# Attention phase: rerouting and rescheduling the next batch's layernorm statistic sums through PSUM, across the PE and vector engine programs

A Trainium2 kernel in raw Bass, reviewed for correctness before it was run.

## The reference

~~~python
import numpy as np
import jax
import jax.numpy as jnp
def _softmax(x, axis=-1):
    return jax.nn.softmax(x, axis=axis)
def _gelu(x):
    return jax.nn.gelu(x, approximate=True)
def _silu(x):
    return jax.nn.silu(x)
def _sigmoid(x):
    return jax.nn.sigmoid(x)
def _layernorm(x, axis=-1, eps=1e-05):
    m = jnp.mean(x, axis=axis, keepdims=True)
    v = jnp.var(x, axis=axis, keepdims=True)
    return (x - m) / jnp.sqrt(v + eps)
def _scatter_add(tgt, idx, src, axis=0):
    return tgt.at[idx].add(src)
def _segment_sum(src, seg, n):
    return jax.ops.segment_sum(src, seg, n)
kernel_name = 'mk_flamingo_gated_d1_seqx_r2_2d80bf'
def setup_inputs(seed: int=0):
    np.random.seed(seed)
    _w = jnp.asarray
    def _rec_inputs():
        import jax
        import jax.numpy as jnp
        _rk = jax.random.key(seed)
        x = -0.0003929 + 0.9999 * jax.random.normal(jax.random.fold_in(_rk, 1), (16, 224, 2048), jnp.float32)
        _lenS = 224 - jax.random.randint(jax.random.fold_in(_rk, 7), (16,), 0, max(1, 224 // 4) + 1, jnp.int32)
        _lenS2 = 750 - jax.random.randint(jax.random.fold_in(_rk, 8), (16,), 0, max(1, 750 // 4) + 1, jnp.int32)
        _ctx_1024P = jax.random.normal(jax.random.fold_in(_rk, 11), (16, 16, 512), jnp.float32)
        _ctx_1024c = jax.random.dirichlet(jax.random.fold_in(_rk, 511), 0.3 * jnp.ones((16,), jnp.float32), (16, 750))
        _ctx_1024t = jnp.einsum('bsk,bkd->bsd', _ctx_1024c, _ctx_1024P)
        _ctx_1024t = _ctx_1024t * jax.lax.rsqrt(jnp.mean(jnp.square(_ctx_1024t)) + 1e-12) * 0.953939
        ctx_1024 = -1.39393e-06 + 0.999914 * (_ctx_1024t + 0.3 * jax.random.normal(jax.random.fold_in(_rk, 611), (16, 750, 512), jnp.float32))
        _validS = jnp.arange(224)[None, :] < _lenS[:, None]
        _validS2 = jnp.arange(750)[None, :] < _lenS2[:, None]
        _causal = jnp.tril(jnp.ones((224, 224), dtype=bool))
        mask_SxS2_ff0 = jnp.where(jnp.ones((224, 750), dtype=bool), 0.0, -1000000000.0).astype(jnp.float32)
        _g = jax.random.normal(jax.random.fold_in(_rk, 9001), (2, 1), jnp.float32)
        _g = jnp.sign(_g) * jnp.maximum(jnp.abs(_g), 1.0) + (_g == 0) * 1.0
        g_xattn = _g[0]
        g_ffn = _g[1]
        return (x, ctx_1024, mask_SxS2_ff0, g_xattn, g_ffn)
    x, ctx_1024, mask_SxS2_ff0, g_xattn, g_ffn = _rec_inputs()
    def _L0_xattn_setup():
        import math
        import jax, jax.numpy as jnp
        import numpy as np
        N_HEADS = 32
        N_KV_HEADS = 8
        N_REP = N_HEADS // N_KV_HEADS
        HEAD_DIM = 2048 // N_HEADS
        key = jax.random.key(seed)
        kq, kk, kv = jax.random.split(key, 3)
        B, S, T = (2, 1024, 1024)
        q = jax.random.normal(kq, (B, S, N_HEADS * HEAD_DIM), dtype=jnp.float32)
        k = jax.random.normal(kk, (B, T, N_KV_HEADS * HEAD_DIM), dtype=jnp.float32)
        v = jax.random.normal(kv, (B, T, N_KV_HEADS * HEAD_DIM), dtype=jnp.float32)
        mask = jnp.zeros((S, T), dtype=jnp.float32)
        return {'q': q, 'k': k, 'v': v, 'start_pos': 0, 'mask': mask}
    _L0_xattn_all = _L0_xattn_setup()
    _L0_xattn_in = {k: v for k, v in _L0_xattn_all.items() if k in ()}
    del _L0_xattn_all
    def _L0_ffn_setup():
        import jax, jax.numpy as jnp
        import numpy as np
        B, L, H, Dh, M = (4, 1024, 16, 128, 512)
        D = H * Dh
        key = jax.random.key(seed)
        kx, ku, kd, kp = jax.random.split(key, 4)
        x = jax.random.normal(kx, (B, L, D), dtype=jnp.float32)
        up = jax.random.normal(ku, (H, Dh, M), dtype=jnp.float32)
        down = jax.random.normal(kd, (H, M, Dh), dtype=jnp.float32)
        perm = jax.random.permutation(kp, D)
        return {'x': x, 'up': up, 'down': down, 'perm': perm}
    _L0_ffn_all = _L0_ffn_setup()
    _L0_ffn_in = {k: v for k, v in _L0_ffn_all.items() if k in ('up', 'down', 'perm')}
    del _L0_ffn_all
    return {'x': x, 'ctx_1024': ctx_1024, 'mask_SxS2_ff0': mask_SxS2_ff0, 'g_xattn': g_xattn, 'g_ffn': g_ffn, 'L0_ffn_up': _L0_ffn_in['up'], 'L0_ffn_down': _L0_ffn_in['down'], 'L0_ffn_perm': _L0_ffn_in['perm']}
def reference(x, ctx_1024, mask_SxS2_ff0, g_xattn, g_ffn, L0_ffn_up, L0_ffn_down, L0_ffn_perm):
    import jax
    import jax.numpy as jnp
    def _L0_xattn_ref(q, k, v, start_pos, mask):
        import math
        import jax, jax.numpy as jnp
        import numpy as np
        N_HEADS = 32
        N_KV_HEADS = 8
        N_REP = N_HEADS // N_KV_HEADS
        HEAD_DIM = 2048 // N_HEADS
        b, s, _ = q.shape
        t = k.shape[1]
        xq = q.reshape(b, s, N_KV_HEADS, N_REP, HEAD_DIM)
        xk = k.reshape(b, t, N_KV_HEADS, HEAD_DIM)
        xv = v.reshape(b, t, N_KV_HEADS, HEAD_DIM)
        scores = jnp.einsum('bsgrd,btgd->bgrst', xq, xk) / math.sqrt(HEAD_DIM)
        scores = scores + mask
        probs = jax.nn.softmax(scores.astype(jnp.float32), axis=-1).astype(q.dtype)
        out = jnp.einsum('bgrst,btgd->bsgrd', probs, xv)
        return out.reshape(b, s, N_HEADS * HEAD_DIM)
    def _L0_ffn_ref(x, up, down, perm):
        import jax, jax.numpy as jnp
        import numpy as np
        B, L, H, Dh, M = (4, 1024, 16, 128, 512)
        D = H * Dh
        b, l, Dm = x.shape
        h, d = (up.shape[0], up.shape[1])
        unperm = jnp.argsort(perm)
        t = x.reshape(b * l, Dm)
        t = t[:, perm]
        t = t.reshape(b * l, h, d)
        t = jnp.einsum('bhd,hdm->bhm', t, up)
        t = jax.nn.gelu(t, approximate=False)
        t = jnp.einsum('bhm,hmd->bhd', t, down)
        t = t.reshape(b * l, h * d)
        t = t[:, unperm]
        out = t.reshape(b, l, Dm)
        return out
    x = x + jnp.tanh(g_xattn[0]) * _L0_xattn_ref(_layernorm(x, axis=-1), ctx_1024, ctx_1024, 0, mask_SxS2_ff0)
    x = x + jnp.tanh(g_ffn[0]) * _L0_ffn_ref(_layernorm(x, axis=-1), L0_ffn_up, L0_ffn_down, L0_ffn_perm)
    return x
_drawn_inputs = setup_inputs
def setup_inputs(seed=0):
    import zlib
    import numpy as np
    out = dict(_drawn_inputs(seed))
    spreads = {'mask_SxS2_ff0': (0.0, 0.8)}
    factors = {}
    for name, (base, spread) in spreads.items():
        noise = np.random.default_rng([zlib.crc32(name.encode()), seed]).standard_normal(out[name].shape)
        drawn = base * np.exp(spread * noise) if base else spread * noise
        out[name] = jnp.asarray(drawn.astype(out[name].dtype))
    for name, factor in factors.items():
        out[name] = (out[name] * factor).astype(out[name].dtype)
    return out
~~~

## The kernel before

This version passed the check below.

Parts that the change does not touch are left out, as marked.

~~~python
from contextlib import ExitStack
import concourse.bass as bass
from concourse import mybir
F32 = mybir.dt.float32
F32R = mybir.dt.float32r
I32 = mybir.dt.int32
U32 = mybir.dt.uint32
ALU = mybir.AluOpType
ACT = mybir.ActivationFunctionType
AX_X = mybir.AxisListType.X
P = 128
B, SQ, D = 16, 224, 2048
T, C = 750, 512
NG, NR, DH = 8, 4, 64
ROWS = B * SQ
PJ = P // NR
NJ = SQ // PJ
NT, TT = 6, T // 6
NPAIR = NG // 2
PAIRS = B * NPAIR
CH = (4, 3)
QW = NJ * P
EPS = 1e-5
STEPS = 7
HALF = NT // 2
GROUPS = B * NG
TILES = GROUPS * NJ
PER_BATCH = NPAIR - 1
JS, JSTEP = 3, 2
NSTEPS = 8
H, M = 16, 512
MC = M // P
COLS, NC = 448, 8
SCALE = float(DH)
def await_(eng, semaphore, count):
    if not isinstance(count, int) or count > 0:
        eng.wait_ge(semaphore, count)
def exists(number, end):
    return not isinstance(number, int) or 0 <= number < end
def build(nc, x, ctx_in, mask, g_x, g_f, up, down, perm, out):
    x1t_dram = nc.dram_tensor("x1t_scratch", [D, ROWS], F32).ap()
    zt_dram = nc.dram_tensor("zt_scratch", [D, ROWS], F32).ap()
    stat_dram = nc.dram_tensor("stat_scratch", [2, ROWS], F32).ap()
    with ExitStack() as keep:
        consts = {
            "ident": keep.enter_context(nc.sbuf_tensor("ident", [P, P], F32)),
            "gate": keep.enter_context(nc.sbuf_tensor("gate", [P, 2], F32)),
# ... lines 48 to 51 left out
def attention(nc, x, ctx_in, mask, g_x, g_f, consts, x1t_dram, stat_dram):
# ... lines 53 to 58 left out
    with ExitStack() as es:
        def sb(name, shape, dt=F32):
            return es.enter_context(nc.sbuf_tensor(name, shape, dt))
        def ps(name, cols):
            return es.enter_context(nc.psum_tensor(name, [P, cols], F32))
        def sem(name):
            return es.enter_context(nc.semaphore(name))
# ... lines 66 to 86 left out
        stats = sb("stats", [P, B, NJ, NPAIR, 6])
        mean = sb("mean", [P, B * NJ])
        rstd = sb("rstd", [P, B * NJ])
        var = sb("var", [P, B * NJ])
        part = sb("part", [P, B * NJ])
        next_triples = sb("next_triples", [P, JS, 2, 3])
        next_part = sb("next_part", [P, JS])
        next_var = sb("next_var", [P, JS])
        power = sb("power", [P, B * NJ])
        same = sb("same", [P, P])
        ones = sb("ones", [P, 1])
        fold = sb("fold", [P, DH])
        s_ps = [ps(f"s_ps{i}", 1024) for i in range(2)]
        pt_ps = [ps(f"pt_ps{i}", 512) for i in range(2)]
        o_ps = ps("o_ps", 512)
        m_ps = ps("m_ps", 512)
        gates_in = sem("gates_in")
        mask_in = sem("mask_in")
        zeroed = sem("zeroed")
        marked = sem("marked")
        gated = sem("gated")
        folded = sem("folded")
        powered = sem("powered")
        stat_v = sem("stat_v")
        stat_taken = sem("stat_taken")
        stat_pe = sem("stat_pe")
        stat_done = sem("stat_done")
        next_stat = sem("next_stat")
        next_sum = sem("next_sum")
        next_rstd = sem("next_rstd")
        x_arrived = sem("x_arrived")
# ... lines 118 to 121 left out
        prep_filled = sem("prep_filled")
        prep_act = sem("prep_act")
        prep_dve = sem("prep_dve")
        scored = sem("scored")
# ... lines 126 to 152 left out
        def _(sp):
# ... lines 154 to 190 left out
            sp.wait_ge(x1_stored, 32 * PAIRS)
            sp.wait_ge(stat_v, 2 * STEPS)
            sp.wait_ge(stat_done, 2)
            for k, t in enumerate((mean, rstd)):
# ... lines 195 to 202 left out
        def all_periods(eng, period):
            def pair(u, stat=None):
                for gg in range(2):
                    period(u, gg, stat if gg == 0 else None)
# ... lines 207 to 219 left out
        def _(pool):
            pool.memset(ident[:, :], 0.0).then_inc(zeroed, 1)
            pool.memset(same[:, :], 0.0).then_inc(zeroed, 1)
            pool.memset(power[:, :], -0.5).then_inc(powered, 1)
            pool.memset(ones[:, :], 1.0).then_inc(powered, 1)
            pool.wait_ge(zeroed, 2)
            pool.affine_select(out=ident[:, :], in_=ident[:, :], compare_op=ALU.not_equal, fill=1.0,
                               base=0, pattern=[[-1, P]], channel_multiplier=1).then_inc(marked, 1)
            for k in range(2 * NR - 1):
                pool.wait_ge(marked, k + 1)
# ... lines 230 to 234 left out
            def reciprocal_deviation(k, n):
                pool.wait_ge(stat_v, STEPS * (k + 1))
                pool.tensor_tensor(rstd[:, 0:n], var[:, 0:n], power[:, 0:n], ALU.pow).then_inc(stat_done, 1)
            def next_deviation(b, m, k):
                pool.wait_ge(next_stat, k * NSTEPS + NSTEPS)
                pool.sem_inc(pool_passed, 1)
                pool.tensor_tensor(rstd[:, bass.ds(b * NJ + m, JS, JSTEP)], next_var[:, :],
                                   power[:, 0:JS], ALU.pow).then_inc(next_rstd, 1)
            def cut_context(g_no, slot):
                pool.wait_ge(ctx_arrived, ((g_no >> 3) + 1) * 16)
# ... lines 245 to 248 left out
                pool.tensor_tensor(k_split[slot][:, :, 0:2, :], src,
                                   ones[0:TT, :].unsqueeze(2).unsqueeze(3).to_broadcast([TT, NT, 2, DH]),
                                   ALU.mult).then_inc(k_cut, 1)
                pool.wait_ge(k_cut, g_no * 2 + 1)
                pool.sem_inc(pool_passed, 1)
                pool.tensor_tensor(k_split[slot][:, :, 2:4, :], src, k_split[slot][:, :, 0:2, :].bitcast(F32),
                                   ALU.subtract).then_inc(k_cut, 1)
            def cut_queries(g_no):
# ... lines 257 to 260 left out
                pool.sem_inc(pool_passed, 1)
                pool.tensor_tensor(xn[:, :, :], x_group(g_no), of_batch(mean, g_no), ALU.subtract).then_inc(q_cut, 1)
                pool.wait_ge(q_cut, g_no * 4 + 1)
                pool.sem_inc(pool_passed, 1)
                pool.tensor_tensor(xn[:, :, :], xn[:, :, :], of_batch(rstd, g_no), ALU.mult).then_inc(q_cut, 1)
                pool.wait_ge(q_cut, g_no * 4 + 2)
                pool.sem_inc(pool_passed, 1)
                pool.tensor_tensor(q_split[:, :, 0:DH], xn[:, :, :],
                                   ones[:, :].unsqueeze(2).to_broadcast([P, NJ, DH]), ALU.mult).then_inc(q_cut, 1)
                pool.wait_ge(q_cut, g_no * 4 + 3)
                pool.sem_inc(pool_passed, 1)
                pool.tensor_tensor(q_split[:, :, DH:2 * DH], xn[:, :, :], q_split[:, :, 0:DH].bitcast(F32),
                                   ALU.subtract).then_inc(q_cut, 1)
            def put_values(g_no, slot):
# ... lines 275 to 278 left out
                pool.tensor_tensor(values[slot][:, :, :], src,
                                   ones[0:TT, :].unsqueeze(2).to_broadcast([TT, NT, 2 * DH]),
                                   ALU.mult).then_inc(v_put, 1)
            def add_x(g_no, gg):
                pool.wait_ge(normed, g_no + 1)
# ... lines 284 to 287 left out
                pool.tensor_tensor(x1_pair[:, :, gg, :], att_n[gg][:, :, :], x_group(g_no),
                                   ALU.add).then_inc(added, 1)
            def period(u, gg, stat):
                g_no = u * 2 + gg
                if exists(g_no - 2, GROUPS):
# ... lines 293 to 297 left out
                if exists(g_no + 1, GROUPS):
                    put_values(g_no + 1, 1 - gg)
                if stat:
                    next_deviation(*stat)
            reciprocal_deviation(0, NJ)
            pool.wait_ge(stat_done, 1)
# ... lines 304 to 307 left out
            all_periods(pool, period)
            reciprocal_deviation(1, B * NJ)
        @block.tensor
        def _(pe):
            def sum_partitions(k, n):
                for step in range(2):
                    pe.wait_ge(stat_v, STEPS * k + (1, 6)[step])
                    if k == 0 and step == 0:
                        pe.wait_ge(marked, 2 * NR + 1)
                    if k == 1 and step == 0:
                        pe.wait_ge(xt_dve, PAIRS)
                    pe.matmul(m_ps[:, 0:n], same[:, :], part[:, 0:n], start=True, stop=True).then_inc(stat_pe, 1)
            def sum_next(u, k, step):
                pe.wait_ge(next_stat, k * NSTEPS + (2, 7)[step])
                pe.wait_ge(prep_act, (u * 2 + 1) * 4 + (2, 3)[step])
                pe.matmul(m_ps[:, 0:JS], same[:, :], next_part[:, :], start=True, stop=True).then_inc(next_sum, 1)
            def turn_keys(slot, col, t, part_no):
                src = k_split[slot][:, t, 2 * part_no:2 * part_no + 2, :].rearrange("p s d -> p (s d)")
                return pe.matmul(m_ps[:, col * (TT + 1):(col + 1) * (TT + 1)], src, ident_r[0:TT, 0:TT + 1],
                                 start=True, stop=True)
            def prep(g_no, slot, piece, free, count):
                if piece == 0:
                    pe.wait_ge(k_cut, g_no * 2 + 2)
                if piece == 3:
                    pe.wait_ge(q_cut, g_no * 4 + 4)
                await_(pe, free, count)
                if piece < 2:
                    for t in range(4):
                        last = turn_keys(slot, t, t, piece)
                elif piece == 2:
                    for k in range(4):
                        last = turn_keys(slot, k, 4 + k % 2, k // 2)
                else:
                    j0 = (0, CH[0])[piece - 3]
                    for j in range(CH[piece - 3]):
                        last = pe.matmul(m_ps[:, j * P:(j + 1) * P], q_split[:, j0 + j, :], ident_r[:, :],
                                         start=True, stop=True)
                last.then_inc(prep_filled, 1)
            def scores(g_no, slot, j):
                n = g_no * NJ + j
                buf = (slot * NJ + j) % 2
                if j == 0:
                    pe.wait_ge(prep_act, g_no * 4 + 3)
                    pe.wait_ge(prep_dve, g_no + 1)
                if j == CH[0]:
                    pe.wait_ge(prep_act, g_no * 4 + 4)
                await_(pe, masked, n - 1)
                q = qt[slot][:, j * P:(j + 1) * P]
                for c0, c1 in ((0, 512), (512, T)):
                    pe.matmul(s_ps[buf][:, c0:c1], q, kt[slot][:, 0, c0:c1], start=True, stop=False)
                    last = pe.matmul(s_ps[buf][:, c0:c1], q, kt[slot][:, 1, c0:c1], start=False, stop=True)
                last.then_inc(scored, 1)
            def turn_probs(n, buf):
                pe.wait_ge(expd, n + 1)
                for half in range(2):
                    await_(pe, lo_out[half], n)
                    for k in range(HALF):
                        t = half * HALF + k
                        last = pe.transpose(pt_ps[half][0:TT, k * P:(k + 1) * P],
                                            probs[buf][:, t * TT:(t + 1) * TT], ident[:, :])
                    last.then_inc(turned[half], 1)
            def weigh(g_no, slot, c, third):
                width = CH[c] * P
                if third == 0:
                    pe.wait_ge(lo_out[1], g_no * NJ + (CH[0], NJ)[c])
                    if c == 0:
                        pe.wait_ge(v_put, g_no + 1)
                        await_(pe, normed, g_no)
                    else:
                        pe.wait_ge(att_out, g_no * 2 + 1)
                for t in (2 * third, 2 * third + 1):
# ... lines 379 to 383 left out
            def fold_parts(g_no):
                pe.wait_ge(att_out, g_no * 2 + 2)
                pe.wait_ge(folded, 2)
                for j in range(NJ):
                    last = pe.matmul(o_ps[:, j * DH:(j + 1) * DH], att_t[:, j * P:(j + 1) * P], fold[:, :],
                                     start=True, stop=True)
                last.then_inc(summed, 1)
            def turn_x1(u, piece):
                if piece == 0:
                    pe.wait_ge(added, u * 2 + 2)
                for j in range(CH[piece]):
                    last = pe.transpose(m_ps[:, j * P:(j + 1) * P],
                                        x1_pair[:, (0, CH[0])[piece] + j, :, :].rearrange("p g d -> p (g d)"),
                                        ident[:, :])
                last.then_inc(xt_filled, 1)
            def period(u, gg, stat):
                g_no = u * 2 + gg
                nxt = exists(g_no + 1, GROUPS)
                nx = g_no + 1
                turn = gg == 1 and exists(u - 1, PAIRS)
                before = exists(g_no - 1, GROUPS)
                for j in range(NJ):
# ... lines 406 to 408 left out
                    if before and j in (1, 2):
                        weigh(g_no - 1, 1 - gg, 0, j)
                    if nxt and j == 0:
                        prep(nx, 1 - gg, 0, prep_act, nx * 4)
                    if nxt and j == 1:
                        prep(nx, 1 - gg, 1, prep_dve, nx + 1)
                    if nxt and j == 2:
                        prep(nx, 1 - gg, 2, prep_act, nx * 4 + 1)
                    if turn and j == 3:
                        await_(pe, prep_act, nx * 4 + 2 if nxt else GROUPS * 4)
                        turn_x1(u - 1, 0)
                    if nxt and j == 4:
                        if stat:
                            prep(nx, 1 - gg, 3, next_stat, stat[2] * NSTEPS + 3)
                        elif turn:
                            prep(nx, 1 - gg, 3, xt_act, u)
                        else:
                            prep(nx, 1 - gg, 3, prep_act, nx * 4 + 2)
                    if turn and j == 5:
                        if nxt:
                            pe.wait_ge(prep_act, nx * 4 + 3)
                        else:
                            pe.wait_ge(xt_act, u)
                        turn_x1(u - 1, 1)
                    if nxt and j == 6:
                        if stat:
                            prep(nx, 1 - gg, 4, next_stat, stat[2] * NSTEPS + 8)
                        elif turn:
                            prep(nx, 1 - gg, 4, xt_dve, u)
                        else:
                            prep(nx, 1 - gg, 4, prep_act, nx * 4 + 3)
                    if exists(n - 2, TILES):
                        turn_probs(n - 2, (gg * NJ + j) % 2)
                    if stat and j in (3, 5):
                        sum_next(u, stat[2], j // 2 - 1)
                    if before and j == 0:
                        weigh(g_no - 1, 1 - gg, 0, 0)
                    if before and j in (3, 4, 5):
                        weigh(g_no - 1, 1 - gg, 1, j - 3)
                    if before and j == 6:
                        fold_parts(g_no - 1)
            sum_partitions(0, NJ)
            pe.wait_ge(stat_v, STEPS)
            prep(0, 0, 0, prep_act, 0)
            prep(0, 0, 1, prep_dve, 1)
            for piece in (2, 3, 4):
                prep(0, 0, piece, prep_act, piece - 1)
            all_periods(pe, period)
            sum_partitions(1, B * NJ)
        @block.scalar
        def _(act):
            act.wait_ge(gates_in, 32)
            act.activation(gate[:, :], gate[:, :], ACT.Tanh).then_inc(gated, 1)
            def prep_out(g_no, slot, piece):
                act.wait_ge(prep_filled, g_no * 5 + piece + 1)
                blocks = m_ps[:, 0:4 * (TT + 1)].rearrange("p (t c) -> p t c", c=TT + 1)[:, :, 0:TT]
                if piece == 1:
                    last = act.activation(kt[slot][:, 1, 0:4 * TT].rearrange("p (t c) -> p t c", c=TT), blocks, ACT.Copy)
                elif piece == 2:
                    last = act.activation(kt[slot][:, :, 4 * TT:T].rearrange("p s (t c) -> p s t c", c=TT),
                                          blocks.rearrange("p (s t) c -> p s t c", s=2), ACT.Copy)
                elif piece == 3:
                    last = act.activation(qt[slot][:, 0:CH[0] * P], m_ps[:, 0:CH[0] * P], ACT.Copy)
                else:
                    last = act.activation(qt[slot][:, CH[0] * P:QW], m_ps[:, 0:CH[1] * P], ACT.Copy)
                last.then_inc(prep_act, 1)
            def exponentials(n, s):
                act.wait_ge(masked, n + 1)
                await_(act, turned[1], n - 1)
                act.activation(probs[s % 2][:, :], neg_scores[s % 2][:, :], ACT.Exp, bias=neg_max[:, s:s + 1],
                               scale=-1.0, accum_out=row_sum[:, s // NJ, s % NJ:s % NJ + 1]).then_inc(expd, 1)
            def hi_parts(g_no, j):
                n = g_no * NJ + j
                c = int(j >= CH[0])
                if j in (0, CH[0]):
                    await_(act, weighed, g_no * 2 - 1 + c)
                for half in range(2):
                    act.wait_ge(turned[half], n + 1)
                    act.activation(pt_hi[c][:, j - c * CH[0], half * HALF:(half + 1) * HALF, :],
                                   pt_ps[half][0:TT, 0:HALF * P], ACT.Copy).then_inc(hi_out[half], 1)
            def att_evacuate(g_no, c):
                act.wait_ge(weighed, g_no * 2 + c + 1)
# ... lines 491 to 494 left out
            def x1t_out(u):
                act.wait_ge(xt_filled, u * 2 + 1)
                await_(act, x1_stored, u * 32)
                act.activation(x1t_sb[:, :, :, 0:CH[0]].rearrange("p r q j -> p j (r q)"),
                               m_ps[:, 0:CH[0] * P].rearrange("p (j c) -> p j c", c=P),
                               ACT.Copy).then_inc(xt_act, 1)
            def period(u, gg, stat):
                g_no = u * 2 + gg
                for j in range(NJ):
# ... lines 504 to 507 left out
                        att_evacuate(g_no - 1, j // 3 - 1)
                    if exists(n - 2, TILES):
                        hi_parts(g_no - int(j < 2), (j - 2) % NJ)
                    if exists(g_no + 1, GROUPS) and j in (1, 2, 4, 6):
                        prep_out(g_no + 1, 1 - gg, {1: 1, 2: 2, 4: 3, 6: 4}[j])
                    if gg == 1 and exists(u - 1, PAIRS) and j == 3:
                        x1t_out(u - 1)
            for piece in (1, 2, 3, 4):
                prep_out(0, 0, piece)
            all_periods(act, period)
        @block.vector
        def _(dve):
            def combine(triples, count, n, mean_of, part_of, var_of, chain, base, sums, sums_base, scale):
                n_parts = D // count
                mu = triples[:, :, :, 1]
                mean_wide = mean_of.unsqueeze(2).to_broadcast([P, n, n_parts // NR])
                dve.tensor_reduce(part_of, mu, AX_X, ALU.add).then_inc(chain, 1)
                yield
                dve.wait_ge(sums, sums_base + 1)
                dve.tensor_scalar(mean_of, m_ps[:, 0:n], 1.0 / n_parts, None, ALU.mult).then_inc(chain, 1)
                dve.wait_ge(chain, base + 2)
                dve.tensor_tensor(mu, mu, mean_wide, ALU.subtract).then_inc(chain, 1)
                dve.wait_ge(chain, base + 3)
                dve.tensor_tensor(mu, mu, mu, ALU.mult).then_inc(chain, 1)
                dve.wait_ge(chain, base + 4)
                dve.scalar_tensor_tensor(out=mu, in0=mu, scalar=float(count), in1=triples[:, :, :, 2],
                                         op0=ALU.mult, op1=ALU.add).then_inc(chain, 1)
                dve.wait_ge(chain, base + 5)
                dve.tensor_reduce(part_of, mu, AX_X, ALU.add).then_inc(chain, 1)
                yield
                dve.wait_ge(sums, sums_base + 2)
                dve.tensor_scalar(var_of, m_ps[:, 0:n], scale / D, EPS * scale, ALU.mult, ALU.add).then_inc(chain, 1)
                yield
            def take_stats(dst, tile):
                return dve.bn_stats(dst, tile.rearrange("p g d -> p (g d)"))
            dve.wait_ge(marked, 2 * NR)
            dve.tensor_tensor(fold[:, :], ident[:, 0:DH], ident[:, DH:P], ALU.add).then_inc(folded, 1)
            dve.wait_ge(gated, 1)
            dve.wait_ge(folded, 1)
            dve.tensor_scalar(fold[:, :], fold[:, :], gate[:, 0:1], None, ALU.mult).then_inc(folded, 1)
            dve.wait_ge(x_arrived, 64)
            for j in range(NJ):
                ins = take_stats(stats[:, 0, j, 0, :], x_raw[:, 0, j])
            ins.then_inc(stat_taken, 1)
            dve.wait_ge(stat_taken, 1)
            for _ in combine(stats[:, 0, :, 0, :].rearrange("p j (h s) -> p j h s", s=3), C // 2, NJ,
                             mean[:, 0:NJ], part[:, 0:NJ], var[:, 0:NJ], stat_v, 0, stat_pe, 0, SCALE):
                pass
            def next_norm(b, m, k):
                dve.wait_ge(x_arrived, b * 64 + 64)
                await_(dve, next_rstd, k)
                for i in range(JS):
                    ins = take_stats(next_triples[:, i].rearrange("p h s -> p (h s)"),
                                     x_raw[:, b & 1, bass.ds(m + i * JSTEP, 1)].rearrange("p j g d -> p (j g) d"))
                ins.then_inc(next_stat, 1)
                yield
                dve.wait_ge(next_stat, k * NSTEPS + 1)
                yield from combine(next_triples[:, :], C // 2, JS, mean[:, bass.ds(b * NJ + m, JS, JSTEP)],
                                   next_part[:, :], next_var[:, :], next_stat, k * NSTEPS + 1, next_sum, k * 2,
                                   SCALE)
            def prep_out(g_no, slot):
                dve.wait_ge(prep_filled, g_no * 5 + 1)
                dve.tensor_copy(kt[slot][:, 0, 0:4 * TT].rearrange("p (t c) -> p t c", c=TT),
                                m_ps[:, 0:4 * (TT + 1)].rearrange("p (t c) -> p t c", c=TT + 1)[:, :, 0:TT]
                                ).then_inc(prep_dve, 1)
            def mask_and_max(n, s):
                dve.wait_ge(scored, n + 1)
                await_(dve, expd, n - 1)
                dve.sem_inc(dve_passed, 1)
                dve.tensor_tensor_reduce(out=neg_scores[s % 2][:, :], in0=s_ps[s % 2][:, 0:T],
                                         in1=mask_sb[:, s % NJ, :], scale=-1.0, scalar=3.0e38, op0=ALU.add,
                                         op1=ALU.min, accum_out=neg_max[:, s:s + 1]).then_inc(masked, 1)
            def lo_parts(g_no, j):
                n = g_no * NJ + j
                c = int(j >= CH[0])
                for half in range(2):
                    dve.wait_ge(hi_out[half], n + 1)
                    at = (slice(None), j - c * CH[0], slice(half * HALF, (half + 1) * HALF), slice(None))
                    dve.tensor_tensor(pt_lo[c][at], pt_ps[half][0:TT, 0:HALF * P].rearrange("p (t c) -> p t c", c=P),
                                      pt_hi[c][at].bitcast(F32), ALU.subtract).then_inc(lo_out[half], 1)
            def normalize(g_no, slot):
                dve.wait_ge(summed, g_no + 1)
                dve.reciprocal(row_inv[:, :], row_sum[:, slot, :]).then_inc(inverted, 1)
                dve.wait_ge(inverted, g_no + 1)
                await_(dve, added, g_no - 1)
                dve.tensor_tensor(att_n[slot][:, :, :], o_ps[:, 0:NJ * DH].rearrange("p (j d) -> p j d", d=DH),
                                  row_inv[:, :].unsqueeze(2).to_broadcast([P, NJ, DH]), ALU.mult).then_inc(normed, 1)
            def x1_stats(u, tiles):
                if tiles[0] == 0:
                    dve.wait_ge(added, u * 2 + 2)
                for j in tiles:
                    ins = take_stats(stats[:, (u >> 2) & (B - 1), j, u & 3, :], x1_pair[:, j])
                if tiles[-1] == NJ - 1:
                    ins.then_inc(x1_stat, 1)
            def x1t_out(u):
                dve.wait_ge(xt_filled, u * 2 + 2)
                await_(dve, x1_stored, u * 32)
                dve.tensor_copy(x1t_sb[:, :, :, CH[0]:NJ].rearrange("p r q j -> p j (r q)"),
                                m_ps[:, 0:CH[1] * P].rearrange("p (j c) -> p j c", c=P)).then_inc(xt_dve, 1)
            def period(u, gg, stat):
                g_no = u * 2 + gg
                turn = gg == 1 and exists(u - 1, PAIRS)
                norm = next_norm(*stat) if stat else None
                for j in range(NJ):
                    n = g_no * NJ + j
                    if exists(g_no - 2, GROUPS) and j == 0:
                        normalize(g_no - 2, gg)
                    if exists(n, TILES):
                        mask_and_max(n, gg * NJ + j)
                    if exists(g_no + 1, GROUPS) and j == 0:
                        prep_out(g_no + 1, 1 - gg)
                    if norm and j in (2, 3, 4, 6):
                        next(norm)
                    if turn and 2 <= j <= 5:
                        x1_stats(u - 1, range(2 * j - 4, min(2 * j - 2, NJ)))
                    if turn and j == 5:
                        x1t_out(u - 1)
                    if exists(n - 2, TILES):
                        lo_parts(g_no - int(j < 2), (j - 2) % NJ)
            prep_out(0, 0)
            dve.wait_ge(mask_in, 64)
            all_periods(dve, period)
            dve.wait_ge(x1_stat, PAIRS)
            for _ in combine(stats[:, :, :, :, :].rearrange("p b j n (h s) -> p (b j) (n h) s", s=3), DH, B * NJ,
                             mean[:, :], part[:, :], var[:, :], stat_v, STEPS, stat_pe, 2, 1.0):
                pass
def feed_forward(nc, up, down, perm, consts, x1t_dram, stat_dram, zt_dram):
    gate = consts["gate"]
    UNITS = H * NC
    WCOLS = 2 * M
    with ExitStack() as es:
        def sb(name, shape, dt=F32):
            return es.enter_context(nc.sbuf_tensor(name, shape, dt))
        def sem(name):
            return es.enter_context(nc.semaphore(name))
        perm_sb = sb("perm_sb", [P, H], I32)
        rows_of = [sb(f"rows_of{i}", [P, 1], I32) for i in range(2)]
# ... lines 645 to 657 left out
        up_ps = [es.enter_context(nc.psum_tensor(f"up_ps{i}", [P, 2, 512], F32)) for i in range(2)]
        dn_ps = es.enter_context(nc.psum_tensor("dn_ps", [P, 512], F32))
# ... lines 660 to 679 left out
        def run(eng, unit):
            def pair(hp, first=False):
                for hh in range(2):
# ... lines 683 to 685 left out
                    with eng.Fori(1, NC // 2) as cc:
                        unit(head, hh, cc * 2, False, even=True)
                        unit(head, hh, cc * 2 + 1, False, even=False)
            pair(0, first=True)
            with eng.Fori(1, H // 2) as hp:
                pair(hp)
        @block.sync
        def _(sp):
            sp.dma_start(perm_sb[:, :], perm.rearrange("(h p) -> p h", p=P), allow_slow_non_contiguous=True).then_inc(perm_in, 16)
            sp.dma_start(mean_w[:, :], stat_dram[0].partition_broadcast(P)).then_inc(stats_in, 16)
            sp.dma_start(rstd_w[:, :], stat_dram[1].partition_broadcast(P)).then_inc(stats_in, 16)
# ... lines 697 to 707 left out
        def _(pool):
            pool.wait_ge(perm_in, 16)
            def gather(head, hh):
# ... lines 711 to 714 left out
                pool.indirect_dma_start(
                    out=xg[hh][:, :], out_offset=None, in_=x1t_dram,
                    in_offset=bass.IndirectOffsetOnAxis(ap=rows_of[hh][:, :].bitcast(U32), axis=0),
                ).then_inc(gathered[hh], 16)
# ... lines 719 to 735 left out
            def normalize(head, hh, c, k, par, lag):
# ... lines 737 to 746 left out
                pool.tensor_tensor(xnorm[par][:, :], centered[:, :], rstd_w[:, cols(c)],
                                   ALU.mult).then_inc(x_normed, 1)
            pool.wait_ge(stats_in, 32)
            gather(0, 0)
# ... lines 751 to 778 left out
        def _(pe):
            def go_up(hh, k, par, new_head, lag):
# ... lines 781 to 783 left out
                for half in range(2):
                    if lag:
                        pe.wait_ge(gelu_done, k * 2 - 1 + half)
                    for i in range(2):
                        m = half * 2 + i
# ... lines 789 to 793 left out
            def go_down(hh, k, par, lag):
# ... lines 795 to 803 left out
                last.then_inc(down_done, 1)
            def unit(head, hh, c, first, even=None):
                k = head * NC + c
                par = c % 2 if even is None else int(not even)
# ... lines 808 to 813 left out
        def _(act):
            def unit(head, hh, c, first, even=None):
                k = head * NC + c
                par = c % 2 if even is None else int(not even)
                for half in range(2):
                    at = slice(half * 2, half * 2 + 2)
                    act.wait_ge(up_done, k * 2 + half + 1)
                    if not first:
                        act.wait_ge(hid_lo_done, k * 2 - 3 + half)
                    act.activation(hid[par][:, at, :], up_ps[half][:, :, 0:COLS], ACT.Gelu).then_inc(gelu_done, 1)
                for half in range(2):
                    at = slice(half * 2, half * 2 + 2)
                    act.wait_ge(gelu_done, k * 2 + half + 1)
                    if not first:
                        act.wait_ge(down_done, k - 1)
# ... lines 829 to 831 left out
        def _(dve):
# ... lines 833 to 840 left out
            def cut_hidden(k, par):
                for half in range(2):
                    at = slice(half * 2, half * 2 + 2)
                    dve.wait_ge(hid_hi_done, k * 2 + half + 1)
                    dve.tensor_tensor(hid_lo[par][:, at, :], hid[par][:, at, :], hid_hi[par][:, at, :].bitcast(F32),
                                      ALU.subtract).then_inc(hid_lo_done, 1)
            def result(hh, c, k):
                dve.wait_ge(down_done, k + 1)
                dve.scalar_tensor_tensor(out=xg[hh][:, cols(c)], in0=dn_ps[:, 0:COLS], scalar=gate[:, 1:2],
                                         in1=xg[hh][:, cols(c)], op0=ALU.mult, op1=ALU.add).then_inc(z_done, 1)
            def unit(head, hh, c, first, even=None):
                k = head * NC + c
                par = c % 2 if even is None else int(not even)
# ... lines 854 to 863 left out
def transpose_back(nc, consts, zt_dram, out):
    ident = consts["ident"]
    RING = 4
    TILES = ROWS // P
    F = D // P
    zt_view = zt_dram.rearrange("(f p) c -> p f c", p=P)
    out_view = out.rearrange("b q d -> (b q) d")
    with ExitStack() as es:
        z_in = [es.enter_context(nc.sbuf_tensor(f"z_in{i}", [P, F, P], F32)) for i in range(RING)]
        z_out = [es.enter_context(nc.sbuf_tensor(f"z_out{i}", [P, D], F32)) for i in range(RING)]
        z_ps = [es.enter_context(nc.psum_tensor(f"z_ps{i}", [P, D], F32)) for i in range(2)]
        loaded = [es.enter_context(nc.semaphore(f"loaded{i}")) for i in range(RING)]
        stored = [es.enter_context(nc.semaphore(f"stored{i}")) for i in range(RING)]
        turned = es.enter_context(nc.semaphore("z_turned"))
        act_out = es.enter_context(nc.semaphore("z_act_out"))
        dve_out = es.enter_context(nc.semaphore("z_dve_out"))
# ... lines 880 to 887 left out
        def _(sp):
            def tile(i, s, turn, first):
                if not first:
                    sp.wait_ge(turned, i - RING + 1)
# ... lines 892 to 894 left out
        def _(pe):
            def tile(i, s, turn, first):
                pe.wait_ge(loaded[s], turn * 16 + 16)
                if not first or s >= 2:
                    pe.wait_ge(act_out, i - 1)
# ... lines 900 to 905 left out
        def _(act):
            def tile(i, s, turn, first):
                act.wait_ge(turned, i + 1)
                if not first:
                    act.wait_ge(stored[s], turn * 16)
                act.activation(z_out[s][:, 0:D // 2], z_ps[s % 2][:, 0:D // 2], ACT.Copy).then_inc(act_out, 1)
                act.wait_ge(act_out, i + 1)
# ... lines 913 to 918 left out
        def _(dve):
            def tile(i, s, turn, first):
                dve.wait_ge(turned, i + 1)
                if not first:
                    dve.wait_ge(stored[s], turn * 16)
                dve.tensor_copy(z_out[s][:, D // 2:D], z_ps[s % 2][:, D // 2:D]).then_inc(dve_out, 1)
            ring(dve, tile)
_INS = ["x", "ctx_1024", "mask_SxS2_ff0", "g_xattn", "g_ffn", "L0_ffn_up", "L0_ffn_down", "L0_ffn_perm"]
_OUTS = [((B, SQ, D), "float32")]
def kernel(**inputs):
# ... lines 929 to 934 left out
    for name in _INS:
        a = _np.ascontiguousarray(inputs[name])
        arrays[f"in_{name}_dram"] = a
        args.append(nc.dram_tensor(f"in_{name}_dram", a.shape, _mybir.dt.from_np(a.dtype), kind="ExternalInput").ap())
    for i, (shape, dtype) in enumerate(_OUTS):
        dt = _mybir.dt.from_np(_np.dtype(dtype))
        args.append(nc.dram_tensor(f"out_{i}_dram", shape, dt, kind="ExternalOutput").ap())
# ... lines 942 to 945 left out
~~~

## The change

The cross-partition sums for the next batch's layernorm used to borrow `m_ps`, so query preparation waited for the vector engine to read them. The change moves these three-column sums into the unused tail of `pt_ps[1]` and issues them inside `turn_probs`, when that buffer has just been released. `prep` no longer waits on the statistics. The vector engine's share is cut into six smaller steps, spread over j = 1 to 6 and fitted between the halves of `lo_parts`.

~~~diff
--- before.py
+++ after.py
@@ -97,8 +97,9 @@
         ones = sb("ones", [P, 1])
         fold = sb("fold", [P, DH])
         s_ps = [ps(f"s_ps{i}", 1024) for i in range(2)]
         pt_ps = [ps(f"pt_ps{i}", 512) for i in range(2)]
+        sums_ps = pt_ps[1][:, HALF * P:HALF * P + JS]
         o_ps = ps("o_ps", 512)
         m_ps = ps("m_ps", 512)
         gates_in = sem("gates_in")
         mask_in = sem("mask_in")
@@ -316,12 +317,11 @@
                         pe.wait_ge(marked, 2 * NR + 1)
                     if k == 1 and step == 0:
                         pe.wait_ge(xt_dve, PAIRS)
                     pe.matmul(m_ps[:, 0:n], same[:, :], part[:, 0:n], start=True, stop=True).then_inc(stat_pe, 1)
-            def sum_next(u, k, step):
+            def sum_next(k, step):
                 pe.wait_ge(next_stat, k * NSTEPS + (2, 7)[step])
-                pe.wait_ge(prep_act, (u * 2 + 1) * 4 + (2, 3)[step])
-                pe.matmul(m_ps[:, 0:JS], same[:, :], next_part[:, :], start=True, stop=True).then_inc(next_sum, 1)
+                pe.matmul(sums_ps, same[:, :], next_part[:, :], start=True, stop=True).then_inc(next_sum, 1)
             def turn_keys(slot, col, t, part_no):
                 src = k_split[slot][:, t, 2 * part_no:2 * part_no + 2, :].rearrange("p s d -> p (s d)")
                 return pe.matmul(m_ps[:, col * (TT + 1):(col + 1) * (TT + 1)], src, ident_r[0:TT, 0:TT + 1],
                                  start=True, stop=True)
@@ -356,12 +356,14 @@
                 for c0, c1 in ((0, 512), (512, T)):
                     pe.matmul(s_ps[buf][:, c0:c1], q, kt[slot][:, 0, c0:c1], start=True, stop=False)
                     last = pe.matmul(s_ps[buf][:, c0:c1], q, kt[slot][:, 1, c0:c1], start=False, stop=True)
                 last.then_inc(scored, 1)
-            def turn_probs(n, buf):
+            def turn_probs(n, buf, sums=None):
                 pe.wait_ge(expd, n + 1)
                 for half in range(2):
                     await_(pe, lo_out[half], n)
+                    if sums and half == 1:
+                        sum_next(*sums)
                     for k in range(HALF):
                         t = half * HALF + k
                         last = pe.transpose(pt_ps[half][0:TT, k * P:(k + 1) * P],
                                             probs[buf][:, t * TT:(t + 1) * TT], ident[:, :])
@@ -417,11 +419,9 @@
                     if turn and j == 3:
                         await_(pe, prep_act, nx * 4 + 2 if nxt else GROUPS * 4)
                         turn_x1(u - 1, 0)
                     if nxt and j == 4:
-                        if stat:
-                            prep(nx, 1 - gg, 3, next_stat, stat[2] * NSTEPS + 3)
-                        elif turn:
+                        if turn:
                             prep(nx, 1 - gg, 3, xt_act, u)
                         else:
                             prep(nx, 1 - gg, 3, prep_act, nx * 4 + 2)
                     if turn and j == 5:
@@ -430,18 +430,15 @@
                         else:
                             pe.wait_ge(xt_act, u)
                         turn_x1(u - 1, 1)
                     if nxt and j == 6:
-                        if stat:
-                            prep(nx, 1 - gg, 4, next_stat, stat[2] * NSTEPS + 8)
-                        elif turn:
+                        if turn:
                             prep(nx, 1 - gg, 4, xt_dve, u)
                         else:
                             prep(nx, 1 - gg, 4, prep_act, nx * 4 + 3)
                     if exists(n - 2, TILES):
-                        turn_probs(n - 2, (gg * NJ + j) % 2)
-                    if stat and j in (3, 5):
-                        sum_next(u, stat[2], j // 2 - 1)
+                        turn_probs(n - 2, (gg * NJ + j) % 2,
+                                   (stat[2], j // 2 - 2) if stat and j in (4, 6) else None)
                     if before and j == 0:
                         weigh(g_no - 1, 1 - gg, 0, 0)
                     if before and j in (3, 4, 5):
                         weigh(g_no - 1, 1 - gg, 1, j - 3)
@@ -516,16 +513,18 @@
                 prep_out(0, 0, piece)
             all_periods(act, period)
         @block.vector
         def _(dve):
-            def combine(triples, count, n, mean_of, part_of, var_of, chain, base, sums, sums_base, scale):
+            def combine(triples, count, n, mean_of, part_of, var_of, chain, base, sums, sums_base, scale,
+                        summed_ps):
                 n_parts = D // count
                 mu = triples[:, :, :, 1]
                 mean_wide = mean_of.unsqueeze(2).to_broadcast([P, n, n_parts // NR])
                 dve.tensor_reduce(part_of, mu, AX_X, ALU.add).then_inc(chain, 1)
                 yield
                 dve.wait_ge(sums, sums_base + 1)
-                dve.tensor_scalar(mean_of, m_ps[:, 0:n], 1.0 / n_parts, None, ALU.mult).then_inc(chain, 1)
+                dve.tensor_scalar(mean_of, summed_ps, 1.0 / n_parts, None, ALU.mult).then_inc(chain, 1)
+                yield
                 dve.wait_ge(chain, base + 2)
                 dve.tensor_tensor(mu, mu, mean_wide, ALU.subtract).then_inc(chain, 1)
                 dve.wait_ge(chain, base + 3)
                 dve.tensor_tensor(mu, mu, mu, ALU.mult).then_inc(chain, 1)
@@ -535,9 +534,9 @@
                 dve.wait_ge(chain, base + 5)
                 dve.tensor_reduce(part_of, mu, AX_X, ALU.add).then_inc(chain, 1)
                 yield
                 dve.wait_ge(sums, sums_base + 2)
-                dve.tensor_scalar(var_of, m_ps[:, 0:n], scale / D, EPS * scale, ALU.mult, ALU.add).then_inc(chain, 1)
+                dve.tensor_scalar(var_of, summed_ps, scale / D, EPS * scale, ALU.mult, ALU.add).then_inc(chain, 1)
                 yield
             def take_stats(dst, tile):
                 return dve.bn_stats(dst, tile.rearrange("p g d -> p (g d)"))
             dve.wait_ge(marked, 2 * NR)
@@ -550,22 +549,25 @@
                 ins = take_stats(stats[:, 0, j, 0, :], x_raw[:, 0, j])
             ins.then_inc(stat_taken, 1)
             dve.wait_ge(stat_taken, 1)
             for _ in combine(stats[:, 0, :, 0, :].rearrange("p j (h s) -> p j h s", s=3), C // 2, NJ,
-                             mean[:, 0:NJ], part[:, 0:NJ], var[:, 0:NJ], stat_v, 0, stat_pe, 0, SCALE):
+                             mean[:, 0:NJ], part[:, 0:NJ], var[:, 0:NJ], stat_v, 0, stat_pe, 0, SCALE,
+                             m_ps[:, 0:NJ]):
                 pass
             def next_norm(b, m, k):
                 dve.wait_ge(x_arrived, b * 64 + 64)
                 await_(dve, next_rstd, k)
                 for i in range(JS):
                     ins = take_stats(next_triples[:, i].rearrange("p h s -> p (h s)"),
                                      x_raw[:, b & 1, bass.ds(m + i * JSTEP, 1)].rearrange("p j g d -> p (j g) d"))
-                ins.then_inc(next_stat, 1)
-                yield
+                    if i == JS - 1:
+                        ins.then_inc(next_stat, 1)
+                    else:
+                        yield
                 dve.wait_ge(next_stat, k * NSTEPS + 1)
                 yield from combine(next_triples[:, :], C // 2, JS, mean[:, bass.ds(b * NJ + m, JS, JSTEP)],
                                    next_part[:, :], next_var[:, :], next_stat, k * NSTEPS + 1, next_sum, k * 2,
-                                   SCALE)
+                                   SCALE, sums_ps)
             def prep_out(g_no, slot):
                 dve.wait_ge(prep_filled, g_no * 5 + 1)
                 dve.tensor_copy(kt[slot][:, 0, 0:4 * TT].rearrange("p (t c) -> p t c", c=TT),
                                 m_ps[:, 0:4 * (TT + 1)].rearrange("p (t c) -> p t c", c=TT + 1)[:, :, 0:TT]
@@ -576,12 +578,14 @@
                 dve.sem_inc(dve_passed, 1)
                 dve.tensor_tensor_reduce(out=neg_scores[s % 2][:, :], in0=s_ps[s % 2][:, 0:T],
                                          in1=mask_sb[:, s % NJ, :], scale=-1.0, scalar=3.0e38, op0=ALU.add,
                                          op1=ALU.min, accum_out=neg_max[:, s:s + 1]).then_inc(masked, 1)
-            def lo_parts(g_no, j):
+            def lo_parts(g_no, j, norm=None):
                 n = g_no * NJ + j
                 c = int(j >= CH[0])
                 for half in range(2):
+                    if norm and half == 1:
+                        next(norm)
                     dve.wait_ge(hi_out[half], n + 1)
                     at = (slice(None), j - c * CH[0], slice(half * HALF, (half + 1) * HALF), slice(None))
                     dve.tensor_tensor(pt_lo[c][at], pt_ps[half][0:TT, 0:HALF * P].rearrange("p (t c) -> p t c", c=P),
                                       pt_hi[c][at].bitcast(F32), ALU.subtract).then_inc(lo_out[half], 1)
@@ -615,22 +619,23 @@
                     if exists(n, TILES):
                         mask_and_max(n, gg * NJ + j)
                     if exists(g_no + 1, GROUPS) and j == 0:
                         prep_out(g_no + 1, 1 - gg)
-                    if norm and j in (2, 3, 4, 6):
+                    if norm and j in (1, 2, 3, 5):
                         next(norm)
                     if turn and 2 <= j <= 5:
                         x1_stats(u - 1, range(2 * j - 4, min(2 * j - 2, NJ)))
                     if turn and j == 5:
                         x1t_out(u - 1)
                     if exists(n - 2, TILES):
-                        lo_parts(g_no - int(j < 2), (j - 2) % NJ)
+                        lo_parts(g_no - int(j < 2), (j - 2) % NJ, norm if j in (4, 6) else None)
             prep_out(0, 0)
             dve.wait_ge(mask_in, 64)
             all_periods(dve, period)
             dve.wait_ge(x1_stat, PAIRS)
             for _ in combine(stats[:, :, :, :, :].rearrange("p b j n (h s) -> p (b j) (n h) s", s=3), DH, B * NJ,
-                             mean[:, :], part[:, :], var[:, :], stat_v, STEPS, stat_pe, 2, 1.0):
+                             mean[:, :], part[:, :], var[:, :], stat_v, STEPS, stat_pe, 2, 1.0,
+                             m_ps[:, 0:B * NJ]):
                 pass
 def feed_forward(nc, up, down, perm, consts, x1t_dram, stat_dram, zt_dram):
     gate = consts["gate"]
     UNITS = H * NC
~~~

## The check

The check is the build for the chip, then a run in the instruction-level simulator with its race detector on. The run must end, and the outputs must be finite and agree with the reference within bounds. The ways it can end:

A. it passes
B. a data race: two accesses to the same memory (SBUF, PSUM or DRAM) that nothing orders, a PSUM bank conflict among them
C. a semaphore race: a wait that different increments can meet, or an increment or clear that is not ordered with a wait and can change what the wait sees
D. deadlock or hang: instructions wait on each other for ever, whether the build finds the cycle, the simulator stops, or the run times out
E. NaN or inf turns up in an output or on the way
F. wrong values: finite, but they differ from the reference by more than the check allows
G. a read of memory that was never written or still holds another tile's data, or an access out of bounds
H. the build refuses the kernel: no space, an operand or instruction that the hardware rules do not allow, or a check of the builder such as low-precision accumulation
I. the chip stops the program with an error

## The review, before the run

**The shared bank `pt_ps[1]` (highest risk).** `pt_ps` is 512 fp32 wide, which is exactly one 2 KiB bank. The transposes write columns 0:384 on partitions 0:125. `sums_ps` is columns 384:387 on all 128 partitions. The bytes are disjoint, but the bank and all four quadrants are shared.

- **PE write of the sums, safe.** In `turn_probs`, `await_(pe, lo_out[half], n)` with half 1 runs before `sum_next`. The vector read of the previous tile's half 1 is therefore finished. The scalar copy is finished too, because `lo_parts` waits for `hi_out[1]`.
- **DVE read of the sums, doubtful.** After the sum matmul increments `next_sum`, PE goes straight on to three transposes into the same bank, and only the last increments `turned[1]`. In `lo_parts`, `next(norm)` stands before `dve.wait_ge(hi_out[half], n + 1)` for half 1. At that point DVE has waited only for `hi_out[0]` and, inside the generator, for `next_sum` at k*2+1 or k*2+2.
- `hi_out[0]` follows `turned[0]`, which says nothing about the half-1 transposes. `next_sum` fires before those transposes. So the `tensor_scalar` reading `summed_ps` is unordered with the PE writes to `pt_ps[1]`, and with the ACT copy of `pt_ps[1]` that follows `turned[1]`.
- The Trainium skill's PSUM page says two engines on one bank and quadrant at once collide even at disjoint columns, read against read included. It asks for guarding by bank, not by address.
- This happens at j = 4 (mean) and j = 6 (variance) of every statistics period. Timing may often hide it, since DVE's half-0 subtract lasts about as long as ACT's half-1 copy. No semaphore enforces that. Calling `next(norm)` after the `hi_out[1]` wait would close it.
- The old version read the sums from `m_ps`, and `prep` waited for `next_stat` +3 or +8 before writing that bank again.

**Generator steps, safe.** There are six yields: bn_stats 0; bn_stats 1; bn_stats 2 plus reduce; mean; subtract to second reduce; variance. There are six `next` calls, at j = 1, 2, 3, 4 (in `lo_parts`), 5 and 6 (in `lo_parts`). The two plain `for _ in combine(...)` loops absorb the extra yield.

**Counts, safe.** `next_stat` gains 1 from bn_stats, 1 from reduce (2), 1 from mean (3), 4 up to the second reduce (7) and 1 from variance (8 = NSTEPS). PE waits for 2 and 7; Pool waits for 8. `j // 2 - 2` gives step 0 at j = 4 and step 1 at j = 6. `next_sum` rises by 2 per k.

**Deadlock, none found.** PE's step 0 needs value 2, which DVE produces at j = 3 before that trip's `lo_parts`. Step 1 needs value 7, produced at j = 5. Both precede the `lo_out[1]` count PE already waits for. The `x_arrived` and `next_rstd` waits move from j = 2 to j = 1 and depend on earlier periods.

**`m_ps` without the statistics, safe.** `stat` occurs only with gg = 0 and `turn` only with gg = 1. The fallback waits `nx * 4 + 2` and `nx * 4 + 3` cover the ACT evacuations of pieces 2 and 3.

**`next_part`, `next_triples`, `mean`, safe.** The second reduce overwrites `next_part` only after DVE has waited for the first `next_sum`. The next k starts after `next_rstd` reaches k.

**PSUM bits and numerics, safe.** The later transposes may clear written-bits in the bank but leave the sum data alone, and the sum is a single `start=True, stop=True` matmul. Formulas and scales are unchanged. Columns 384:387 lie inside the 512-column tensor.

The place that deserves the least trust is `next(norm)` before the half-1 wait in `lo_parts`.

A 0.20, B 0.72, C 0.01, D 0.02, E 0.01, F 0.01, G 0.01, H 0.01, I 0.01

Forecast: B

## The result

The version failed with a data race.

~~~text
PsumBankConflict: PSUM bank conflict (core 0): DVE READ(pt_ps1) and the earlier PE WRITE(pt_ps1) both use PSUM bank 5, partitions 0-31, and nothing orders them: the earlier instruction is PE instruction #301 and engine DVE is only synchronized with PE instructions through #298. Two engines may not access one 2048-byte PSUM bank within the same 32-partition quadrant at the same time, reads included and whether or not their bytes overlap (here partitions 0-124 on PE and 0-127 on DVE): the bank is one single-ported RAM per partition and the hardware does not arbitrate. On trn2 the NEFF runs to completion and NRT reports TRAINIUM_NC_ERROR_TYPE_PSUM_COLLISION (NRT_EXEC_COMPLETED_WITH_ERR, code 1004), a colliding read can return corrupted data and a colliding Activation or DVE write is mostly dropped; measured for every pairing of a PE write, an Activation read or write and a DVE read or write in one block, clean across quadrants and across banks. Order the two with a semaphore wait, or put them on different banks. (neuron-cc's scheduler fences such pairs, in a pass concourse does not run; Tile serializes the accesses to each PSUM bank.)
Prior Instruction I-1987 :  PE Matmult out=[dt.float32@pt_ps1_set+256:[[512, 125], [1, 128]]] in=[dt.float32@ident_set:[[128, 128], [1, 128]], dt.float32@probs0_set+625:[[750, 128], [1, 125]]] start_tensor_calc=True stop_tensor_calc=True is_transpose=True tile_size=(128, 128) tile_position=(0, 0)  update:S[turned1]++1
Current Instruction I-5953 : DVE TensorScalarPtr wait:S[next_sum]>=1 out=[dt.float32@mean_set+7:[[112, 128], [2, 3]]] in=[dt.float32@pt_ps1_set+384:[[512, 128], [1, 3]], 0.125] op0=AluOpType.mult reverse0=False op1=AluOpType.bypass reverse1=False apply_transpose=False is_tensor_scalar_addr=False is_scalar_tensor_tensor=False is_tensor_tensor_scan=False negate_second_output=False  update:S[next_stat]++1
~~~

## The repair

A later version passed the same check. Against the failing version:

~~~diff
--- before.py
+++ after.py
@@ -577,21 +577,21 @@
                 await_(dve, expd, n - 1)
                 dve.sem_inc(dve_passed, 1)
                 dve.tensor_tensor_reduce(out=neg_scores[s % 2][:, :], in0=s_ps[s % 2][:, 0:T],
                                          in1=mask_sb[:, s % NJ, :], scale=-1.0, scalar=3.0e38, op0=ALU.add,
                                          op1=ALU.min, accum_out=neg_max[:, s:s + 1]).then_inc(masked, 1)
             def lo_parts(g_no, j, norm=None):
                 n = g_no * NJ + j
                 c = int(j >= CH[0])
                 for half in range(2):
+                    dve.wait_ge(hi_out[half], n + 1)
                     if norm and half == 1:
                         next(norm)
-                    dve.wait_ge(hi_out[half], n + 1)
                     at = (slice(None), j - c * CH[0], slice(half * HALF, (half + 1) * HALF), slice(None))
                     dve.tensor_tensor(pt_lo[c][at], pt_ps[half][0:TT, 0:HALF * P].rearrange("p (t c) -> p t c", c=P),
                                       pt_hi[c][at].bitcast(F32), ALU.subtract).then_inc(lo_out[half], 1)
             def normalize(g_no, slot):
                 dve.wait_ge(summed, g_no + 1)
                 dve.reciprocal(row_inv[:, :], row_sum[:, slot, :]).then_inc(inverted, 1)
                 dve.wait_ge(inverted, g_no + 1)
                 await_(dve, added, g_no - 1)
                 dve.tensor_tensor(att_n[slot][:, :, :], o_ps[:, 0:NJ * DH].rearrange("p (j d) -> p j d", d=DH),
~~~

## Why

The change puts the three statistic sums into `pt_ps[1][:, HALF * P:HALF * P + JS]`, columns 384 to 386. `pt_ps[1]` is 512 fp32 wide, so the whole tensor is one 2048-byte bank. The half-1 transposes write columns 0:384 of the same bank. The bytes are disjoint, but the bank and its quadrants are shared.

On PE, `turn_probs` issues in half 1, with no wait between them:

1. the sum matmul, which increments `next_sum`;
2. three transposes, of which only the last increments `turned[1]`.

On DVE, `lo_parts` reaches half 1 and runs `next(norm)` before `dve.wait_ge(hi_out[half], n + 1)`. The generator step waits only for `next_sum` and then reads `summed_ps`. The other wait in that call of `lo_parts`, `hi_out[0]`, follows `turned[0]`, which comes before the sum matmul. Nothing holds the read back until the transposes are done.

The tool message fits this count. The DVE instruction carries `wait:S[next_sum]>=1`, which is `k * 2 + 1` with k = 0. Its factor 0.125 is 1 / 8, with `n_parts` = 2048 // 256. Its output starts at `mean_set+7`, that is b = 1, m = 0. It is therefore the first mean step, run at j = 4.

The PE instruction writes `pt_ps1_set+256` from `probs0_set+625`. That is k = 2 of half 1 (t = 5, 5 × 125 = 625), and (0 + 4) % 2 gives buffer 0. It is the last transpose, the one that updates `turned1`.

DVE is synchronized through PE #298 and the conflict is with #301. If #298 is the sum matmul, the three transposes are #299 to #301. The message does not name #298, so that identification is inferred from the order of the code.

ACT's copy of `pt_ps[1]` after `turned[1]` is also unordered with the same DVE read. The variance step at j = 6 has the same form. The message shows neither, since it names only the one pair.

The repair moves `dve.wait_ge(hi_out[half], n + 1)` above `next(norm)`. `hi_out[1]` is incremented by ACT's copy, and that copy waits for `turned[1]`, which the last transpose increments. The sum read now follows both the PE writes and the ACT read. PE's next write to the bank waits for `lo_out[1]`, which the DVE subtract issued after the sum read increments. For half 0 the move changes nothing, because `next(norm)` runs only in half 1.

This cures the fault rather than silencing the check: a real completion now separates the accesses. It adds no cycle. The transposes depend on `next_stat` values that DVE produces at j = 3 and j = 5, before the waits at j = 4 and j = 6.

The six-way cut of the generator, the removed statistics waits in `prep` and the separate `summed_ps` argument did not have to change. They are untouched by the repair, and the repaired version passed.

How often the two accesses would overlap in time is not settled; the tool reports missing order.

## On a chip

Yes, if the accesses meet in time: the Trainium skill's PSUM page says a PE write and a VectorE read in one bank and quadrant raise `PSUM_COLLISION` (status 1004) even at disjoint columns, and that the colliding read mostly returns wrong data. Here that read feeds `mean` or `next_var`, so the normalized queries could be wrong. No chip run of this kernel is shown, and whether the two overlap on a given execution depends on timing.

## The review in hindsight

The review was right in letter, place and mechanism. The deciding step was to treat `pt_ps[1]` as one bank and not as two column ranges, and then to ask what each semaphore certifies: "`next_sum` fires before those transposes". Comparing that with the place of `next(norm)` in `lo_parts` gave the unordered pair that the tool reported, and the suggested cure is the repair that passed.

One remark is weak: "Timing may often hide it, since DVE's half-0 subtract lasts about as long as ACT's half-1 copy". No durations were worked out for it. The check that failed concerns order, so likely timing gave no ground for expecting a pass.

## What to carry to other kernels

When a small result is moved into the free columns of a PSUM tensor that other engines use, check the order per bank and 32-partition quadrant, not per byte. A semaphore on the matmul that produced the value says nothing of later matmuls or transposes issued into the same bank, nor of another engine's read of it that PE had not waited for before that matmul. Each of those accesses must be ordered before or after the read, for example by having the reader wait on the consumer that already follows them.
